# A change to a kernel

A Trainium2 kernel in Tile for eight cores. Each change is traced through the code before it is run; then its result is given, and at the end why.

## The kernel

This version passes the check below.

~~~python
import concourse.bass as bass
from concourse import mybir
from concourse.libnrt import PhysicalAddress, get_dma_mask_from_physical
from concourse.masks import make_identity
from concourse.replica_groups import logical_to_physical_core_id
BF = mybir.dt.bfloat16
F16 = mybir.dt.float16
F32 = mybir.dt.float32
U16 = mybir.dt.uint16
ALU = mybir.AluOpType
ACT = mybir.ActivationFunctionType
AX = mybir.AxisListType
WOFF = 130.0
AOFF = 1536.0
EPS = 1e-5
def input_shard_spec():
    ax = ("core_a", "core_b", "hbm")
    return {
        "x": (None, ax, None),
        "ctx_2048": (None, ax, None),
        "L0_xattn_ssm_kernel": (ax, None),
        "L0_xattn_D": (ax,),
    }
def kernel(tc, ins, outs):
    with tc.sbuf_pool(name="sb", bufs=1) as sb, \
            tc.psum_pool(name="psA", bufs=4) as psA, \
            tc.psum_pool(name="psT", bufs=2) as psT, \
            tc.psum_pool(name="psB", bufs=1) as psB:
        with tc.manual_schedule():
            y, every, col, cc = body(tc, ins, sb, psA, psT, psB)
        finish(tc, outs[0], y, every, col, cc)
def body(tc, ins, sb, psA, psT, psB):
    nc = tc.nc
    V, S, G, T = nc.vector, nc.scalar, nc.gpsimd, nc.tensor
    def st(shape, dt, name):
        return sb.tile(shape, dt, name=name)
    kp = st([1, 2, 384], BF, "kp")
    xr = st([128, 256], BF, "xr")
    kr = st([128, 256], BF, "kr")
    gg = st([128, 4], BF, "gg")
    M = st([128, 2, 256], BF, "M")
    wT = [st([128, 2, 1024], BF, "wgT"), st([128, 2, 1024], BF, "wuT"), st([128, 8, 256], BF, "wdT")]
    wnames = ["L0_ffn_w_gate", "L0_ffn_w_up", "L0_ffn_w_down"]
    ident = st([128, 128], BF, "ident")
    G.dma_start(out=kr[:], in_=ins["ctx_2048"][:, :, :].rearrange("b m l -> m b l"))
    make_identity(nc, ident[:])
    G.dma_start(out=gg[:, 2:4], in_=ins["L0_xattn_D"][:].partition_broadcast(128))
    def load_w(k, hf):
        nc.sync.dma_start_transpose(out=wT[k][:, :, hf * 512:(hf + 1) * 512],
                                    in_=ins[wnames[k]][hf * 512:(hf + 1) * 512, :])
    V.memset(kp[:, :, 0:128], 0.0)
    nc.sync.dma_start(out=xr[:], in_=ins["x"][:, :, :].rearrange("b m l -> m b l"))
    nc.sync.dma_start(out=kp[0:1, :, 128:384], in_=ins["L0_xattn_ssm_kernel"][:, :].unsqueeze(0))
    nc.sync.dma_start(out=gg[:, 0:1], in_=ins["g_xattn"][:].partition_broadcast(128))
    load_w(0, 0)
    kap = kp[:, :, :]
    for h in range(2):
        nc.sync.dma_start(out=M[:, h, :], in_=bass.AP(
            kap.tensor, kap.offset + 128 + 384 * h, [list(kap.ap[0]), [-1, 128], [1, 256]]))
    load_w(0, 1)
    load_w(1, 0)
    load_w(1, 1)
    for hf in range(2):
        nc.sync.dma_start_transpose(out=wT[2][:, :, hf * 128:(hf + 1) * 128],
                                    in_=ins[wnames[2]][hf * 128:(hf + 1) * 128, :])
    identh = st([128, 128], F16, "identh")
    ones = st([128, 128], F32, "ones")
    cst = st([128, 5], F32, "cst")
    onec = st([128, 1], BF, "onec")
    negc = st([128, 1], BF, "negc")
    tg = st([128, 2], F32, "tg")
    wu_ = st([128, 1], F32, "wu_")
    dsc = st([128, 2], F32, "dsc")
    C = st([128, 2, 257], BF, "C")
    Dd = st([128, 2, 128], BF, "Dd")
    wsrc = st([128, 512], BF, "wsrc")
    V.memset(cst[:, 0:1], -0.5)
    V.memset(cst[:, 1:2], -WOFF)
    V.memset(cst[:, 2:3], -AOFF)
    V.memset(cst[:, 3:4], AOFF)
    V.memset(cst[:, 4:5], WOFF)
    S.activation(wu_[:], cst[:, 0:1], ACT.Sigmoid)
    V.memset(wsrc[:], 0.0)
    V.memset(negc[:], -WOFF)
    V.memset(onec[:], 1.0)
    V.memset(ones[:], 1.0 / 262144.0)
    V.memset(C[:], -1.0 / 256.0)
    V.memset(C[:, :, 256:257], 1.0 / 256.0)
    misc = psB.tile([128, 16], F32, name="misc")
    def warm(n, cols=128):
        wrm = psA.tile([128, 512], F32, name="Y", tag="Y")
        for _ in range(n):
            T.matmul(wrm[:, 0:cols], lhsT=wsrc[:, 0:128], rhs=wsrc[:, 0:cols], start=True, stop=True)
    warm(6, 256)
    s6 = st([128, V.BN_STATS_DIM], F32, "s6")
    mv1 = st([128, V.BN_AGGR_DIM], F32, "mv1")
    rs1 = st([128, 1], F32, "rs1")
    rt1 = st([128, 1], F32, "rt1")
    kT = st([128, 2, 128], BF, "kT")
    xTr = st([128, 2, 128], BF, "xTr")
    qT = st([128, 2, 128], BF, "qT")
    qn = st([128, 256], BF, "qn")
    kv = st([128, 2, 2, 8, 8, 8], BF, "kv")
    for lb in range(2):
        V.tensor_tensor(out=C[:, lb, lb * 128:(lb + 1) * 128], in0=C[:, lb, lb * 128:(lb + 1) * 128], in1=ident[:], op=ALU.add)
    V.tensor_copy(identh[:], ident[:])
    V.bn_stats(s6[:], xr[:])
    xTp = psT.tile([128, 2, 128], BF, name="tp", tag="tp")
    for s in range(2):
        T.transpose(xTp[:, s, :], xr[:, s * 128:(s + 1) * 128], ident[:])
    warm(2)
    kTp = psT.tile([128, 2, 128], BF, name="tp", tag="tp")
    for s in range(2):
        T.transpose(kTp[:, s, :], kr[:, s * 128:(s + 1) * 128], ident[:])
    V.bn_aggr(mv1[:], s6[:])
    V.tensor_copy(xTr[:], xTp[:])
    S.copy(kT[:], kTp[:])
    S.activation(tg[:, 0:1], gg[:, 0:1], ACT.Tanh)
    S.copy(dsc[:], gg[:, 2:4])
    for hh in range(2):
        S.activation(Dd[:, hh, :], ident[:], ACT.Copy, scale=dsc[:, hh:hh + 1])
    G.tensor_scalar(out=rs1[:], in0=mv1[:, 1:2], scalar1=1.0, scalar2=EPS, op0=ALU.mult, op1=ALU.add)
    G.tensor_tensor(out=rs1[:], in0=rs1[:], in1=cst[:, 0:1], op=ALU.pow)
    G.tensor_tensor(out=rt1[:], in0=rs1[:], in1=tg[:, 0:1], op=ALU.mult)
    warm(4)
    def mk_kv(E, s, h):
        a = kT[:, s, h * 64:(h + 1) * 64].rearrange("p (i b) -> p i b", i=8)
        E.tensor_tensor(
            out=kv[:, s, h], in0=a.unsqueeze(2).to_broadcast([128, 8, 8, 8]),
            in1=a.unsqueeze(1).to_broadcast([128, 8, 8, 8]), op=ALU.mult)
    x1 = psB.tile([128, 257], F32, name="x1")
    mk_kv(V, 0, 0)
    for s in range(2):
        T.matmul(x1[:], lhsT=xTr[:, s, :], rhs=C[:, s, :], start=(s == 0), stop=False)
    V.tensor_scalar(out=qn[:], in0=xr[:], scalar1=mv1[:, 0:1], scalar2=rt1[:], op0=ALU.subtract, op1=ALU.mult)
    mk_kv(V, 0, 1)
    mk_kv(G, 1, 1)
    G.dma_start(out=gg[:, 1:2], in_=ins["g_ffn"][:].partition_broadcast(128))
    every = st([128, 8, 256], BF, "every")
    P = st([128, 2, 8, 2, 64], BF, "P")
    Y = {}
    qTp = psT.tile([128, 2, 128], BF, name="tp", tag="tp")
    warm(6)
    for s in range(2):
        T.transpose(qTp[:, s, :], qn[:, s * 128:(s + 1) * 128], ident[:])
    def y_mm(lb, h):
        Y[lb, h] = psA.tile([128, 8, 8, 8], F32, name="Y", tag="Y")
        T.matmul(Y[lb, h][:], lhsT=Dd[:, h, :], rhs=kv[:, lb, h], start=True, stop=False)
        if lb:
            T.matmul(Y[1, h][:], lhsT=M[:, h, 128:256], rhs=kv[:, 0, h], start=False, stop=False)
        T.matmul(Y[lb, h][:], lhsT=M[:, h, 0:128], rhs=kv[:, lb, h], start=False, stop=True)
    y_mm(0, 0)
    y_mm(0, 1)
    part = st([128, 6], F32, "part")
    junk = st([128, 2048], BF, "junk")
    junk2 = st([128, 256], BF, "junk2")
    wq = [st([128, 2, 1024], BF, "wgq"), st([128, 2, 1024], BF, "wuq"), st([128, 8, 256], BF, "wdq")]
    ws = [st([128, 1], F32, f"ws{k}") for k in range(3)]
    wi = [st([128, 1], F32, f"wi{k}") for k in range(3)]
    wv = [st([128, 2048], BF, f"wv{k}") for k in range(3)]
    wa = st([128, 1024], BF, "wa")
    wflat = [wT[k][:].rearrange("p a b -> p (a b)") for k in range(3)]
    qflat = [wq[k][:].rearrange("p a b -> p (a b)") for k in range(3)]
    def absum(k, hf):
        n = wT[k].shape[2] // 2
        a = wT[k][:, :, hf * n:(hf + 1) * n]
        o = junk[:, hf * 1024:(hf + 1) * 1024].rearrange("p (a b) -> p a b", a=a.shape[1])
        S.activation(o, a, ACT.Abs, accum_out=part[:, 2 * k + hf:2 * k + hf + 1])
    def tot_mm(k):
        T.matmul(misc[:, 2 * k:2 * k + 2], lhsT=ones[:], rhs=part[:, 2 * k:2 * k + 2], start=True, stop=True)
    def tot_scale(k):
        V.tensor_scalar(out=ws[k][:], in0=misc[:, 2 * k:2 * k + 1], scalar1=misc[:, 2 * k + 1:2 * k + 2], scalar2=EPS,
                        op0=ALU.add, op1=ALU.add)
    def tot_recip(k):
        V.reciprocal(wi[k][:], ws[k][:])
    def round_(k, E=None, lo=0, hi=2048):
        (E or V).tensor_scalar(out=wv[k][:, lo:hi], in0=wflat[k][:, lo:hi], scalar1=wi[k][:], scalar2=WOFF, op0=ALU.mult, op1=ALU.add)
    def clip_(k, E=None, c=None, n=None):
        o, i = wq[k][:], wv[k][:].rearrange("p (a b) -> p a b", a=2)
        if c is not None:
            o, i = o[:, c, :], i[:, c, :]
        else:
            o, i = o[:, :, n * 512:(n + 1) * 512], i[:, :, n * 512:(n + 1) * 512]
        (E or V).tensor_scalar(out=o, in0=i, scalar1=WOFF - 1, scalar2=WOFF + 1, op0=ALU.max, op1=ALU.min)
    def qmult(lb, h, i0=0, i1=8, src=None):
        q = qT[:, lb, h * 64:(h + 1) * 64].rearrange("p (i b) -> p i b", i=8)[:, i0:i1]
        V.tensor_tensor(out=P[:, lb, i0:i1, h, :].rearrange("p i (j b) -> p i j b", j=8),
                        in0=(src if src is not None else Y[lb, h])[:, i0:i1],
                        in1=q.unsqueeze(2).to_broadcast([128, i1 - i0, 8, 8]), op=ALU.mult)
    def x1_mm(lb, i0=0, i1=8, last=False):
        for i in range(i0, i1):
            T.matmul(x1[:], lhsT=P[:, lb, i].rearrange("p h x -> p (h x)"), rhs=C[:, lb, :],
                     start=False, stop=(last and i == i1 - 1))
    absum(0, 0)
    V.tensor_copy(qT[:], qTp[:])
    mk_kv(V, 1, 0)
    y_mm(1, 0)
    y_mm(1, 1)
    qmult(0, 0)
    absum(0, 1)
    tot_mm(0)
    qmult(0, 1)
    x1_mm(0)
    qmult(1, 0, 0, 5)
    absum(1, 0)
    tot_scale(0)
    qmult(1, 1, 0, 5)
    tot_recip(0)
    round_(0, G, 0, 1024)
    x1_mm(1, 0, 5)
    qmult(1, 0, 5, 8)
    qmult(1, 1, 5, 8)
    round_(0, V, 1024, 2048)
    clip_(0, c=1)
    x1_mm(1, 5, 8, last=True)
    absum(1, 1)
    rs2 = st([128, 1], F32, "rs2")
    ssq = st([128, 1], F32, "ssq")
    mean = st([128, 1], F32, "mean")
    x1s = st([128, 256], F32, "x1s")
    am = st([128, 1], F32, "am")
    am2 = st([128, 1], F32, "am2")
    a2 = st([128, 1], F32, "a2")
    sx = st([128, 1], F32, "sx")
    xq = st([128, 256], F16, "xq")
    xT = st([128, 2, 128], BF, "xT")
    V.tensor_reduce(out=am[:], in_=x1[:, 0:256], axis=AX.X, op=ALU.max, apply_absolute_value=True)
    V.tensor_scalar(out=am2[:], in0=am[:], scalar1=EPS ** 1.5, scalar2=1.0 / 127.0, op0=ALU.max, op1=ALU.mult)
    V.reciprocal(a2[:], am2[:])
    S.activation(junk2[:], x1[:, 0:256], ACT.Square, accum_out=ssq[:])
    absum(2, 0)
    V.tensor_scalar(out=xq[:], in0=x1[:, 0:256], scalar1=a2[:], scalar2=AOFF, op0=ALU.mult, op1=ALU.add)
    tot_mm(1)
    tot_scale(1)
    clip_(0, c=0)
    warm(16)
    xqp = psT.tile([128, 2, 128], F16, name="tp", tag="tp")
    for s in range(2):
        T.transpose(xqp[:, s, :], xq[:, s * 128:(s + 1) * 128], identh[:])
    tot_recip(1)
    V.tensor_scalar(out=xT[:], in0=xqp[:], scalar1=AOFF, scalar2=None, op0=ALU.subtract)
    warm(2)
    G.tensor_scalar(out=rs2[:], in0=ssq[:], scalar1=1.0 / 256.0, scalar2=EPS, op0=ALU.mult, op1=ALU.add)
    G.tensor_tensor(out=rs2[:], in0=rs2[:], in1=cst[:, 0:1], op=ALU.pow)
    round_(1)
    fg = st([128, 1], F32, "fg")
    fu = st([128, 1], F32, "fu")
    fi = st([128, 1], F32, "fi")
    cu = st([128, 1], F32, "cu")
    bg = st([128, 1], F32, "bg")
    G.tensor_tensor(out=sx[:], in0=am2[:], in1=rs2[:], op=ALU.mult)
    G.tensor_tensor(out=fg[:], in0=sx[:], in1=ws[0][:], op=ALU.mult)
    for c in range(2):
        T.matmul(misc[:, 8:9], lhsT=xT[:, c, :], rhs=negc[:], start=(c == 0), stop=(c == 1))
    S.activation(bg[:], misc[:, 8:9], ACT.Identity, scale=fg[:])
    S.copy(cu[:], misc[:, 8:9])
    G.tensor_tensor(out=fu[:], in0=sx[:], in1=ws[1][:], op=ALU.mult)
    h = st([128, 2, 512], F32, "h")
    sig = st([128, 2, 512], F32, "sig")
    gps, ups = [], []
    def ffn_mm(k, n, lst):
        p = psA.tile([128, 512], F32, name="Y", tag="Y")
        for c in range(2):
            T.matmul(p[:], lhsT=xT[:, c, :], rhs=wq[k][:, c, n * 512:(n + 1) * 512], start=(c == 0), stop=(c == 1))
        lst.append(p)
    ffn_mm(0, 0, gps)
    ffn_mm(0, 1, gps)
    S.activation(sig[:, 0, :], gps[0][:], ACT.Sigmoid, bias=bg[:], scale=fg[:])
    clip_(1, n=0)
    clip_(1, n=1)
    S.activation(sig[:, 1, :], gps[1][:], ACT.Sigmoid, bias=bg[:], scale=fg[:])
    ffn_mm(1, 0, ups)
    V.tensor_scalar(out=wa[:].bitcast(U16).rearrange("p (a b) -> p a b", a=8), in0=wT[2][:, :, 128:256].bitcast(U16),
                    scalar1=0x7FFF, scalar2=None, op0=ALU.bitwise_and)
    ffn_mm(1, 1, ups)
    for k in range(8):
        T.matmul(misc[:, 6:7], lhsT=wa[:, k * 128:(k + 1) * 128], rhs=onec[:], start=(k == 0), stop=(k == 7))
    S.copy(part[:, 5:6], misc[:, 6:7])
    tot_mm(2)
    S.activation(tg[:, 1:2], gg[:, 1:2], ACT.Tanh)
    S.copy(mean[:], x1[:, 256:257])
    S.activation(x1s[:], x1[:, 0:256], ACT.Identity, bias=mean[:])
    hm = st([128, 2], F32, "hm")
    hs = st([128, 1], F32, "hs")
    ah = st([128, 1], F32, "ah")
    fl = st([128, 1], F32, "fl")
    V.reciprocal(fi[:], fu[:])
    G.tensor_scalar(out=fl[:], in0=fi[:], scalar1=EPS, scalar2=1.0, op0=ALU.mult, op1=ALU.mult)
    for n in range(2):
        V.scalar_tensor_tensor(out=h[:, n, :], in0=ups[n][:], scalar=cu[:], in1=sig[:, n, :], op0=ALU.add, op1=ALU.mult)
    tot_scale(2)
    tot_recip(2)
    round_(2, G, 0, 1024)
    S.activation(wv[2][:, 1024:2048], wflat[2][:, 1024:2048], ACT.Identity, scale=wi[2][:], bias=cst[:, 4:5])
    V.tensor_reduce(out=hm[:, 0:1], in_=h[:].rearrange("p a b -> p (a b)"), axis=AX.X, op=ALU.max, apply_absolute_value=True)
    V.tensor_scalar(out=hs[:], in0=hm[:, 0:1], scalar1=fl[:], scalar2=1.0 / 127.0, op0=ALU.max, op1=ALU.mult)
    V.reciprocal(ah[:], hs[:])
    for hf in range(2):
        S.activation(qflat[2][:, hf * 1024:(hf + 1) * 1024], wv[2][:, hf * 1024:(hf + 1) * 1024], ACT.Sign, bias=cst[:, 1:2])
    col = tc.collective(replica_groups=[list(range(8))], shared_outs=[every[:]], sems=1)
    cc = col.__enter__()
    c1 = st([128, 1], F32, "c1")
    c2 = st([128, 1], F32, "c2")
    c3 = st([128, 1], F32, "c3")
    G.tensor_tensor(out=c1[:], in0=fu[:], in1=ws[2][:], op=ALU.mult)
    G.tensor_tensor(out=c2[:], in0=c1[:], in1=tg[:, 1:2], op=ALU.mult)
    G.tensor_tensor(out=c3[:], in0=c2[:], in1=hs[:], op=ALU.mult)
    hq = st([128, 8, 128], F16, "hq")
    hT = st([128, 8, 128], BF, "hT")
    dn = psB.tile([128, 257], F32, name="x1")[:, 0:256]
    V.tensor_scalar(out=hq[:, 0:4, :].rearrange("p a b -> p (a b)"), in0=h[:, 0, :], scalar1=ah[:], scalar2=AOFF,
                    op0=ALU.mult, op1=ALU.add)
    V.tensor_scalar(out=hq[:, 4:8, :].rearrange("p a b -> p (a b)"), in0=h[:, 1, :], scalar1=ah[:], scalar2=AOFF,
                    op0=ALU.mult, op1=ALU.add)
    warm(30)
    for n in range(2):
        hp = psT.tile([128, 4, 128], F16, name="tp", tag="tp")
        for k in range(4):
            T.transpose(hp[:, k, :], hq[:, n * 4 + k, :], identh[:])
        V.tensor_scalar(out=hT[:, n * 4:(n + 1) * 4, :], in0=hp[:], scalar1=AOFF, scalar2=None, op0=ALU.subtract)
    for c in range(8):
        T.matmul(dn, lhsT=hT[:, c, :], rhs=wq[2][:, c, :], start=(c == 0), stop=(c == 7))
    y = st([128, 256], BF, "y")[:]
    V.scalar_tensor_tensor(out=y, in0=dn, scalar=c3[:], in1=x1s[:], op0=ALU.mult, op1=ALU.add)
    return y, every, col, cc
def finish(tc, out, y, every, col, cc):
    nc = tc.nc
    ov = out[:, :, :].rearrange("b (r m) l -> m b r l", r=8)
    (recv,) = cc.sems
    for arm in tc.SwitchCoreId([mybir.EngineType.Pool, mybir.EngineType.SP], n=128):
        me = arm.logical % 8
        cores = [PhysicalAddress.from_phys(logical_to_physical_core_id(arm.logical - me + r, 0), node_id=0)
                 for r in range(8)]
        masks = [get_dma_mask_from_physical(p.phys, cores[0].phys) for p in cores]
        cc.remote_dma(every[:, me, :], y, remote_sem=recv, pid=cores[0].pnc, routing_id=cores[0].rid,
                      dma_engine_mask=masks[me])
        if me == 0:
            cc.wait_inc(recv, sum(bin(m).count("1") for m in masks), acquire=[every[:]])
            nc.sync.dma_start(out=ov, in_=every[:])
    col.__exit__(None, None, None)
~~~

## The check

Each version is built for the chip and then run in the instruction-level simulator with its race detector on. The run must end, and the outputs must be finite and agree with the reference within bounds. A version can fail by a data race, a semaphore race, a deadlock, NaN or inf, wrong values, a read of memory that it has not written, or a refusal by the build. The simulator fills memory that was never written with NaN and refuses most reads of bytes that still belong to an earlier tile. Tile gives a tile its slot at its first write; tiles of one tag take their slots in the order in which the code first writes them, while other ready work may be reordered; a deadlock over slots is found when the kernel is built.

## Change 1, to the kernel above

~~~diff
--- before.py
+++ after.py
@@ -34,7 +34,7 @@
     V, S, G, T = nc.vector, nc.scalar, nc.gpsimd, nc.tensor
     def st(shape, dt, name):
         return sb.tile(shape, dt, name=name)
-    kp = st([1, 2, 384], BF, "kp")
+    kp = st([1, 384], BF, "kp")
     xr = st([128, 256], BF, "xr")
     kr = st([128, 256], BF, "kr")
     gg = st([128, 4], BF, "gg")
@@ -42,27 +42,32 @@
     wT = [st([128, 2, 1024], BF, "wgT"), st([128, 2, 1024], BF, "wuT"), st([128, 8, 256], BF, "wdT")]
     wnames = ["L0_ffn_w_gate", "L0_ffn_w_up", "L0_ffn_w_down"]
     ident = st([128, 128], BF, "ident")
+    kern = ins["L0_xattn_ssm_kernel"]
+    kern0 = kern[:, :]
+    kap = kp[:, :]
+    V.memset(kp[:, 0:128], 0.0)
+    nc.sync.dma_start(out=xr[:], in_=ins["x"][:, :, :].rearrange("b m l -> m b l"))
     G.dma_start(out=kr[:], in_=ins["ctx_2048"][:, :, :].rearrange("b m l -> m b l"))
+    S.dma_start(out=kp[0:1, 128:384], in_=kern[0:1, :])
+    S.dma_start(out=gg[:, 2:4], in_=ins["L0_xattn_D"][:].partition_broadcast(128))
+    mr = st([128, 256], BF, "mr")
+    G.dma_start(out=mr[:], in_=bass.AP(kern0.tensor, kern0.offset + 129, [[1, 128], [1, 256]]))
     make_identity(nc, ident[:])
-    G.dma_start(out=gg[:, 2:4], in_=ins["L0_xattn_D"][:].partition_broadcast(128))
+    mask = st([128, 128], BF, "mask")
+    V.memset(mask[:], 1.0)
+    G.affine_select(out=mask[:], in_=mask[:], compare_op=ALU.is_ge, fill=0.0, base=0,
+                    pattern=[[1, 128]], channel_multiplier=-1)
+    G.dma_start(out=gg[:, 0:1], in_=ins["g_xattn"][:].partition_broadcast(128))
     def load_w(k, hf):
-        nc.sync.dma_start_transpose(out=wT[k][:, :, hf * 512:(hf + 1) * 512],
-                                    in_=ins[wnames[k]][hf * 512:(hf + 1) * 512, :])
-    V.memset(kp[:, :, 0:128], 0.0)
-    nc.sync.dma_start(out=xr[:], in_=ins["x"][:, :, :].rearrange("b m l -> m b l"))
-    nc.sync.dma_start(out=kp[0:1, :, 128:384], in_=ins["L0_xattn_ssm_kernel"][:, :].unsqueeze(0))
-    nc.sync.dma_start(out=gg[:, 0:1], in_=ins["g_xattn"][:].partition_broadcast(128))
+        n = 128 if k == 2 else 512
+        nc.sync.dma_start_transpose(out=wT[k][:, :, hf * n:(hf + 1) * n],
+                                    in_=ins[wnames[k]][hf * n:(hf + 1) * n, :])
     load_w(0, 0)
-    kap = kp[:, :, :]
-    for h in range(2):
-        nc.sync.dma_start(out=M[:, h, :], in_=bass.AP(
-            kap.tensor, kap.offset + 128 + 384 * h, [list(kap.ap[0]), [-1, 128], [1, 256]]))
+    nc.sync.dma_start(out=M[:, 0, :], in_=bass.AP(kap.tensor, kap.offset + 128, [list(kap.ap[0]), [-1, 128], [1, 256]]))
     load_w(0, 1)
-    load_w(1, 0)
-    load_w(1, 1)
-    for hf in range(2):
-        nc.sync.dma_start_transpose(out=wT[2][:, :, hf * 128:(hf + 1) * 128],
-                                    in_=ins[wnames[2]][hf * 128:(hf + 1) * 128, :])
+    for k in range(1, 3):
+        for hf in range(2):
+            load_w(k, hf)
     identh = st([128, 128], F16, "identh")
     ones = st([128, 128], F32, "ones")
     cst = st([128, 5], F32, "cst")
@@ -74,6 +79,7 @@
     C = st([128, 2, 257], BF, "C")
     Dd = st([128, 2, 128], BF, "Dd")
     wsrc = st([128, 512], BF, "wsrc")
+    xch = st([128, 128], BF, "xch")
     V.memset(cst[:, 0:1], -0.5)
     V.memset(cst[:, 1:2], -WOFF)
     V.memset(cst[:, 2:3], -AOFF)
@@ -105,52 +111,66 @@
         V.tensor_tensor(out=C[:, lb, lb * 128:(lb + 1) * 128], in0=C[:, lb, lb * 128:(lb + 1) * 128], in1=ident[:], op=ALU.add)
     V.tensor_copy(identh[:], ident[:])
     V.bn_stats(s6[:], xr[:])
+    V.bn_aggr(mv1[:], s6[:])
+    V.tensor_scalar(out=rt1[:], in0=mv1[:, 1:2], scalar1=EPS, scalar2=None, op0=ALU.add)
+    G.tensor_tensor(out=rs1[:], in0=rt1[:], in1=cst[:, 0:1], op=ALU.pow)
+    kTp = psT.tile([128, 2, 128], BF, name="tp", tag="tp")
+    for s in range(2):
+        T.transpose(kTp[:, s, :], kr[:, s * 128:(s + 1) * 128], ident[:])
     xTp = psT.tile([128, 2, 128], BF, name="tp", tag="tp")
     for s in range(2):
         T.transpose(xTp[:, s, :], xr[:, s * 128:(s + 1) * 128], ident[:])
-    warm(2)
-    kTp = psT.tile([128, 2, 128], BF, name="tp", tag="tp")
-    for s in range(2):
-        T.transpose(kTp[:, s, :], kr[:, s * 128:(s + 1) * 128], ident[:])
-    V.bn_aggr(mv1[:], s6[:])
-    V.tensor_copy(xTr[:], xTp[:])
-    S.copy(kT[:], kTp[:])
+    warm(3)
+    S.copy(xch[:], ident[:, ::-1])
+    Mp = psA.tile([128, 512], F32, name="Y", tag="Y")
+    T.matmul(Mp[:, 0:256], lhsT=xch[:], rhs=mr[:], start=True, stop=False)
+    V.tensor_copy(kT[:], kTp[:])
+    S.copy(dsc[:], gg[:, 2:4])
+    for hh in (1, 0):
+        S.activation(Dd[:, hh, :], ident[:], ACT.Copy, scale=dsc[:, hh:hh + 1])
+    T.matmul(Mp[:, 0:128], lhsT=ident[:], rhs=Dd[:, 1, :], start=False, stop=True)
+    S.copy(M[:, 1, 128:256], Mp[:, 128:256])
+    S.copy(xTr[:], xTp[:])
     S.activation(tg[:, 0:1], gg[:, 0:1], ACT.Tanh)
-    S.copy(dsc[:], gg[:, 2:4])
-    for hh in range(2):
-        S.activation(Dd[:, hh, :], ident[:], ACT.Copy, scale=dsc[:, hh:hh + 1])
-    G.tensor_scalar(out=rs1[:], in0=mv1[:, 1:2], scalar1=1.0, scalar2=EPS, op0=ALU.mult, op1=ALU.add)
-    G.tensor_tensor(out=rs1[:], in0=rs1[:], in1=cst[:, 0:1], op=ALU.pow)
-    G.tensor_tensor(out=rt1[:], in0=rs1[:], in1=tg[:, 0:1], op=ALU.mult)
-    warm(4)
     def mk_kv(E, s, h):
         a = kT[:, s, h * 64:(h + 1) * 64].rearrange("p (i b) -> p i b", i=8)
         E.tensor_tensor(
             out=kv[:, s, h], in0=a.unsqueeze(2).to_broadcast([128, 8, 8, 8]),
             in1=a.unsqueeze(1).to_broadcast([128, 8, 8, 8]), op=ALU.mult)
     x1 = psB.tile([128, 257], F32, name="x1")
-    mk_kv(V, 0, 0)
-    for s in range(2):
-        T.matmul(x1[:], lhsT=xTr[:, s, :], rhs=C[:, s, :], start=(s == 0), stop=False)
-    V.tensor_scalar(out=qn[:], in0=xr[:], scalar1=mv1[:, 0:1], scalar2=rt1[:], op0=ALU.subtract, op1=ALU.mult)
     mk_kv(V, 0, 1)
-    mk_kv(G, 1, 1)
+    mk_kv(G, 0, 0)
+    mk_kv(G, 1, 0)
     G.dma_start(out=gg[:, 1:2], in_=ins["g_ffn"][:].partition_broadcast(128))
+    V.tensor_scalar(out=qn[:], in0=xr[:], scalar1=mv1[:, 0:1], scalar2=rs1[:], op0=ALU.subtract, op1=ALU.mult)
+    V.tensor_tensor(out=M[:, 1, 0:128], in0=Mp[:, 0:128], in1=mask[:], op=ALU.mult)
+    mk_kv(V, 1, 1)
     every = st([128, 8, 256], BF, "every")
     P = st([128, 2, 8, 2, 64], BF, "P")
     Y = {}
+    def y_new(lb, h):
+        Y[lb, h] = psA.tile([128, 8, 8, 8], F32, name="Y", tag="Y")
+    def y_d(lb, h, start):
+        T.matmul(Y[lb, h][:], lhsT=Dd[:, h, :], rhs=kv[:, lb, h], start=start, stop=False)
+    def y_off(h, start):
+        T.matmul(Y[1, h][:], lhsT=M[:, h, 128:256], rhs=kv[:, 0, h], start=start, stop=False)
+    def y_m(lb, h, start=False):
+        T.matmul(Y[lb, h][:], lhsT=M[:, h, 0:128], rhs=kv[:, lb, h], start=start, stop=True)
+    y_new(0, 1)
     qTp = psT.tile([128, 2, 128], BF, name="tp", tag="tp")
-    warm(6)
     for s in range(2):
         T.transpose(qTp[:, s, :], qn[:, s * 128:(s + 1) * 128], ident[:])
-    def y_mm(lb, h):
-        Y[lb, h] = psA.tile([128, 8, 8, 8], F32, name="Y", tag="Y")
-        T.matmul(Y[lb, h][:], lhsT=Dd[:, h, :], rhs=kv[:, lb, h], start=True, stop=False)
-        if lb:
-            T.matmul(Y[1, h][:], lhsT=M[:, h, 128:256], rhs=kv[:, 0, h], start=False, stop=False)
-        T.matmul(Y[lb, h][:], lhsT=M[:, h, 0:128], rhs=kv[:, lb, h], start=False, stop=True)
-    y_mm(0, 0)
-    y_mm(0, 1)
+    y_m(0, 1, True)
+    y_new(1, 1)
+    y_off(1, True)
+    y_m(1, 1)
+    for s in range(2):
+        T.matmul(x1[:], lhsT=xTr[:, s, :], rhs=C[:, s, :], start=(s == 0), stop=False)
+    y_new(0, 0)
+    y_d(0, 0, True)
+    y_m(0, 0)
+    y_new(1, 0)
+    y_off(0, True)
     part = st([128, 6], F32, "part")
     junk = st([128, 2048], BF, "junk")
     junk2 = st([128, 256], BF, "junk2")
@@ -192,28 +212,29 @@
             T.matmul(x1[:], lhsT=P[:, lb, i].rearrange("p h x -> p (h x)"), rhs=C[:, lb, :],
                      start=False, stop=(last and i == i1 - 1))
     absum(0, 0)
-    V.tensor_copy(qT[:], qTp[:])
-    mk_kv(V, 1, 0)
-    y_mm(1, 0)
-    y_mm(1, 1)
-    qmult(0, 0)
+    V.tensor_scalar(out=qT[:], in0=qTp[:], scalar1=tg[:, 0:1], scalar2=None, op0=ALU.mult)
+    qmult(0, 1)
+    qmult(0, 0, 0, 4)
+    x1_mm(0, 0, 2)
+    y_d(1, 0, False)
+    y_m(1, 0)
+    qmult(0, 0, 4, 8)
+    x1_mm(0, 2, 8)
+    qmult(1, 1)
     absum(0, 1)
+    qmult(1, 0, 0, 5)
+    x1_mm(1, 0, 2)
     tot_mm(0)
-    qmult(0, 1)
-    x1_mm(0)
-    qmult(1, 0, 0, 5)
-    absum(1, 0)
+    x1_mm(1, 2, 5)
+    qmult(1, 0, 5, 8)
     tot_scale(0)
-    qmult(1, 1, 0, 5)
     tot_recip(0)
     round_(0, G, 0, 1024)
-    x1_mm(1, 0, 5)
-    qmult(1, 0, 5, 8)
-    qmult(1, 1, 5, 8)
     round_(0, V, 1024, 2048)
+    x1_mm(1, 5, 8, last=True)
+    absum(1, 0)
+    absum(1, 1)
     clip_(0, c=1)
-    x1_mm(1, 5, 8, last=True)
-    absum(1, 1)
     rs2 = st([128, 1], F32, "rs2")
     ssq = st([128, 1], F32, "ssq")
     mean = st([128, 1], F32, "mean")
@@ -231,15 +252,19 @@
     absum(2, 0)
     V.tensor_scalar(out=xq[:], in0=x1[:, 0:256], scalar1=a2[:], scalar2=AOFF, op0=ALU.mult, op1=ALU.add)
     tot_mm(1)
+    warm(10)
+    xqp = psT.tile([128, 2, 128], F16, name="tp", tag="tp")
+    for s in range(2):
+        T.transpose(xqp[:, s, :], xq[:, s * 128:(s + 1) * 128], identh[:])
+    clip_(0, c=0)
     tot_scale(1)
-    clip_(0, c=0)
-    warm(16)
-    xqp = psT.tile([128, 2, 128], F16, name="tp", tag="tp")
-    for s in range(2):
-        T.transpose(xqp[:, s, :], xq[:, s * 128:(s + 1) * 128], identh[:])
+    V.tensor_scalar(out=wa[:].bitcast(U16).rearrange("p (a b) -> p a b", a=8), in0=wT[2][:, :, 128:256].bitcast(U16),
+                    scalar1=0x7FFF, scalar2=None, op0=ALU.bitwise_and)
     tot_recip(1)
     V.tensor_scalar(out=xT[:], in0=xqp[:], scalar1=AOFF, scalar2=None, op0=ALU.subtract)
-    warm(2)
+    for k in range(8):
+        T.matmul(misc[:, 6:7], lhsT=wa[:, k * 128:(k + 1) * 128], rhs=onec[:], start=(k == 0), stop=(k == 7))
+    S.copy(part[:, 5:6], misc[:, 6:7])
     G.tensor_scalar(out=rs2[:], in0=ssq[:], scalar1=1.0 / 256.0, scalar2=EPS, op0=ALU.mult, op1=ALU.add)
     G.tensor_tensor(out=rs2[:], in0=rs2[:], in1=cst[:, 0:1], op=ALU.pow)
     round_(1)
@@ -255,48 +280,44 @@
     S.activation(bg[:], misc[:, 8:9], ACT.Identity, scale=fg[:])
     S.copy(cu[:], misc[:, 8:9])
     G.tensor_tensor(out=fu[:], in0=sx[:], in1=ws[1][:], op=ALU.mult)
-    h = st([128, 2, 512], F32, "h")
+    h = st([128, 1024], F16, "h")
+    ha = st([128, 1024], F16, "ha")
     sig = st([128, 2, 512], F32, "sig")
     gps, ups = [], []
+    hs = st([128, 1], F32, "hs")
+    ah = st([128, 1], F32, "ah")
+    fl = st([128, 1], F32, "fl")
     def ffn_mm(k, n, lst):
         p = psA.tile([128, 512], F32, name="Y", tag="Y")
         for c in range(2):
             T.matmul(p[:], lhsT=xT[:, c, :], rhs=wq[k][:, c, n * 512:(n + 1) * 512], start=(c == 0), stop=(c == 1))
         lst.append(p)
     ffn_mm(0, 0, gps)
+    tot_mm(2)
     ffn_mm(0, 1, gps)
     S.activation(sig[:, 0, :], gps[0][:], ACT.Sigmoid, bias=bg[:], scale=fg[:])
     clip_(1, n=0)
+    tot_scale(2)
     clip_(1, n=1)
+    tot_recip(2)
+    V.reciprocal(fi[:], fu[:])
     S.activation(sig[:, 1, :], gps[1][:], ACT.Sigmoid, bias=bg[:], scale=fg[:])
     ffn_mm(1, 0, ups)
-    V.tensor_scalar(out=wa[:].bitcast(U16).rearrange("p (a b) -> p a b", a=8), in0=wT[2][:, :, 128:256].bitcast(U16),
-                    scalar1=0x7FFF, scalar2=None, op0=ALU.bitwise_and)
     ffn_mm(1, 1, ups)
-    for k in range(8):
-        T.matmul(misc[:, 6:7], lhsT=wa[:, k * 128:(k + 1) * 128], rhs=onec[:], start=(k == 0), stop=(k == 7))
-    S.copy(part[:, 5:6], misc[:, 6:7])
-    tot_mm(2)
+    G.tensor_scalar(out=fl[:], in0=fi[:], scalar1=EPS, scalar2=1.0 / 127.0, op0=ALU.mult, op1=ALU.mult)
+    round_(2, G, 0, 1024)
+    for n in range(2):
+        V.scalar_tensor_tensor(out=h[:, n * 512:(n + 1) * 512], in0=ups[n][:], scalar=cu[:], in1=sig[:, n, :],
+                               op0=ALU.add, op1=ALU.mult)
+    S.activation(wv[2][:, 1024:2048], wflat[2][:, 1024:2048], ACT.Identity, scale=wi[2][:], bias=cst[:, 4:5])
+    V.tensor_scalar(out=ha[:].bitcast(U16), in0=h[:].bitcast(U16), scalar1=0x7FFF, scalar2=None, op0=ALU.bitwise_and)
+    V.tensor_scalar(out=ha[:], in0=ha[:], scalar1=1.0 / 127.0, scalar2=fl[:], op0=ALU.mult, op1=ALU.max, accum_out=hs[:])
+    V.reciprocal(ah[:], hs[:])
+    for hf in range(2):
+        S.activation(qflat[2][:, hf * 1024:(hf + 1) * 1024], wv[2][:, hf * 1024:(hf + 1) * 1024], ACT.Sign, bias=cst[:, 1:2])
     S.activation(tg[:, 1:2], gg[:, 1:2], ACT.Tanh)
     S.copy(mean[:], x1[:, 256:257])
     S.activation(x1s[:], x1[:, 0:256], ACT.Identity, bias=mean[:])
-    hm = st([128, 2], F32, "hm")
-    hs = st([128, 1], F32, "hs")
-    ah = st([128, 1], F32, "ah")
-    fl = st([128, 1], F32, "fl")
-    V.reciprocal(fi[:], fu[:])
-    G.tensor_scalar(out=fl[:], in0=fi[:], scalar1=EPS, scalar2=1.0, op0=ALU.mult, op1=ALU.mult)
-    for n in range(2):
-        V.scalar_tensor_tensor(out=h[:, n, :], in0=ups[n][:], scalar=cu[:], in1=sig[:, n, :], op0=ALU.add, op1=ALU.mult)
-    tot_scale(2)
-    tot_recip(2)
-    round_(2, G, 0, 1024)
-    S.activation(wv[2][:, 1024:2048], wflat[2][:, 1024:2048], ACT.Identity, scale=wi[2][:], bias=cst[:, 4:5])
-    V.tensor_reduce(out=hm[:, 0:1], in_=h[:].rearrange("p a b -> p (a b)"), axis=AX.X, op=ALU.max, apply_absolute_value=True)
-    V.tensor_scalar(out=hs[:], in0=hm[:, 0:1], scalar1=fl[:], scalar2=1.0 / 127.0, op0=ALU.max, op1=ALU.mult)
-    V.reciprocal(ah[:], hs[:])
-    for hf in range(2):
-        S.activation(qflat[2][:, hf * 1024:(hf + 1) * 1024], wv[2][:, hf * 1024:(hf + 1) * 1024], ACT.Sign, bias=cst[:, 1:2])
     col = tc.collective(replica_groups=[list(range(8))], shared_outs=[every[:]], sems=1)
     cc = col.__enter__()
     c1 = st([128, 1], F32, "c1")
@@ -308,9 +329,9 @@
     hq = st([128, 8, 128], F16, "hq")
     hT = st([128, 8, 128], BF, "hT")
     dn = psB.tile([128, 257], F32, name="x1")[:, 0:256]
-    V.tensor_scalar(out=hq[:, 0:4, :].rearrange("p a b -> p (a b)"), in0=h[:, 0, :], scalar1=ah[:], scalar2=AOFF,
+    V.tensor_scalar(out=hq[:, 0:4, :].rearrange("p a b -> p (a b)"), in0=h[:, 0:512], scalar1=ah[:], scalar2=AOFF,
                     op0=ALU.mult, op1=ALU.add)
-    V.tensor_scalar(out=hq[:, 4:8, :].rearrange("p a b -> p (a b)"), in0=h[:, 1, :], scalar1=ah[:], scalar2=AOFF,
+    V.tensor_scalar(out=hq[:, 4:8, :].rearrange("p a b -> p (a b)"), in0=h[:, 512:1024], scalar1=ah[:], scalar2=AOFF,
                     op0=ALU.mult, op1=ALU.add)
     warm(30)
     for n in range(2):
~~~

### Trace

1. Hunks in order.
- `kp` becomes `[1, 384]`, and only kernel row 0 goes through it.
- Loads are spread over queues. New tiles are `mr` (128 overlapping rows of the kernel in DRAM) and `mask`. `load_w` now covers k=2 as well.
- New tile `xch`.
- The front is reordered. `rt1` is now var+eps and `rs1` its power. `Mp` (tag Y) builds M for head 1, kT/xTr swap engines, and `tg` leaves the q scale.
- `mk_kv` calls are redistributed, and `y_mm` splits into `y_new/y_d/y_off/y_m`.
- The Y, qmult, x1 and absum order changes, and `tg` is multiplied in at `qT`.
- The `wa` block and the `misc[:,6:7]` group move up, and `warm(16)` becomes `warm(10)`.
- `h` becomes fp16, `ha` is new, and the absolute maximum comes from `accum_out=hs`. `fl` absorbs 1/127, and the scale-2 chain moves earlier.
- `hq` reads the flat `h`.

2. Head 0 Toeplitz. The source is `kap.offset + 128` with steps `[-1,128],[1,256]`, so indices run from 128-127=1 to 128+255=383, inside 384. Columns 0:128 come from `V.memset(kp[:, 0:128], 0.0)` and 128:384 from `S.dma_start(out=kp[0:1, 128:384], in_=kern[0:1, :])`. All bytes are written, with values kern[0, c-p], or 0 for c<p, as before.

3. Head 1: does `mr` stay in bounds, and does the matmul give the same matrix? `kern0.offset + 129` with `[[1,128],[1,256]]` reaches 129+127+255=511. The local kernel is 2×256=512 elements, so the last is legal. `mr[p,c]=k[129+p+c]`. `xch` is the reversed identity, so `Mp[i,c]=mr[127-i,c]=k[256+c-i]`, which is kern[1,c-i] for c≥i. For c<i it is a finite tail of row 0. A shift by one would spoil every value; p=0,c=127 gives k[256], and row i=127, c=127 is the diagonal, so the shift is right.

4. Mask. `affine_select` with `pattern=[[1,128]]`, `channel_multiplier=-1`, `is_ge` keeps 1 where c-p≥0 and fills 0 elsewhere. The tile is first written by `V.memset(mask[:], 1.0)`. The product `M[:, 1, 0:128] = Mp[:,0:128]*mask` clears the row-0 tail. Columns 128:256 have c-i≥1, so no mask is needed there and `S.copy(M[:, 1, 128:256], ...)` is complete.

5. PSUM bits of `Mp`. The first matmul covers 0:256 with start=True; the second adds `ident.T @ Dd1`, the diagonal D, to 0:128 with start=False. The Trainium skill's PSUM page says a matmul without `first_mm` adds where the bit is set, and the first matmul set them. Columns 128:256 never get their own stop. That page also says `last_mm` has no observable effect and a synchronised mid-group read is allowed. The stop at 0:128 precedes the copy anyway.
M1's diagonal becomes bf16(k0+D), a relative error of about 2^-9, on the order of the rounding `P` already takes. ScalarE and VectorE both read this bank; Tile's bank tracker serialises them.

6. Is D applied once to each head? Head 1 uses `y_m(0,1,True)` and `y_off(1,True); y_m(1,1)` with D inside M. Head 0 uses `y_d(0,0,True); y_m(0,0)` and `y_off(0,True); y_d(1,0,False); y_m(1,0)`. Each Y has exactly one start, first in its own bank. All four `kv` blocks are written: VectorE (0,1),(1,1); GpSimd (0,0),(1,0).

7. Tag Y, four slots, by first write: warm 0, warm(3) 1, Mp 2, Y01 3, Y11 0, Y00 1, Y10 2. Y10 needs both readers of Mp. The ScalarE copy waits only for PE's two Mp matmuls, and the VectorE multiply follows kT, kv01 and qn, none of which needs Y10. Next come warm(10) 3, gps0 1, gps1 0, ups0 2, ups1 3 and warm(30) 1. Y01 was read by `qmult(0, 1)` before warm(10) needs its slot. No cycle here.

8. Tag tp, two slots: kTp, xTp, qTp, xqp, hp, hp. qTp waits for `V.tensor_copy(kT[:], kTp[:])`, which VectorE issues before `qn`. xqp waits for `S.copy(xTr[:], xTp[:])`, early. Banks: 4+2+2=8.

9. Engine cycles at the front. PE waits for `xch`, `mr`, `Dd1`, then `qn`. ScalarE goes xch, dsc, Dd, then waits for Mp. VectorE's `qn` waits for GpSimd's `pow`, issued before GpSimd's kv work, which itself waits for VectorE's earlier kT copy. GpSimd's affine_select waits only for an early memset. Each edge points backwards.

10. Q scale. `rs1=(var+eps)^-0.5`, and `tg[:,0:1]` is one broadcast gate, so applying it after the transpose gives the same product with one extra bf16 rounding. `tanh` is on ScalarE before the `qT` read.

11. x1 accumulation. `x1_mm(0,0,2)` needs P rows 0–1: head 1 from `qmult(0,1)`, head 0 from `qmult(0,0,0,4)`. Rows 2–7 follow `qmult(0,0,4,8)`. For lb=1, rows 0–4 follow `qmult(1,1)` and `qmult(1,0,0,5)`, and rows 5–7 the last piece. That makes 16 terms, with one start and one stop in x1's own bank.

12. `misc` starts clear a whole bank's bits. The `[:,6:7]` chain k=0..7 is contiguous on PE, then the `[:,8:9]` pair, then `tot_mm(2)`. No other start falls inside an open chain, and cleared bits leave data readable. `part[:,4]` comes from `absum(2,0)` and `part[:,5]` from the ScalarE copy, both before `tot_mm(2)`.
VectorE writes `wa` before `xT`, so PE's chain is not waiting for something behind it. `tot_scale(2)` waits for PE after `ffn_mm(0,0)`, which needs only `wq[0]` and `xT`.

13. fp16 `h`: overflow? |u| is at most 256·127=32512 and sigmoid is at most 1, below 65504. `ha` is made by clearing the sign bit with 16-bit views, then scaled by 1/127; `fl` enters as `scalar2` with `op1=ALU.max`. Does `accum_out` give a maximum or a sum? A sum would inflate hs. The op follows `op1=ALU.max`, as the code is evidently written; the Trainium skill does not state which op the accumulator takes. Under the reading that op1 reduces, hs = max(max|h|/127, EPS·fi/127), which equals the old value whether `fl` acts per element or as the seed. This is an open dependency on the builder. `hs` is F32, so the accumulation target is not low precision. fp16 keeps 11 significant bits against 8-bit quantisation, so only a few ties can shift.

14. Legality of moved DMAs. The DMA page says HWDGE cannot cast. `L0_xattn_D` moves from GpSimd to ScalarE's queue; its dtype is not printed. Other inputs (`x`, kernel, `g_xattn`) already went to BF tiles through sync without a cast, so the inputs appear to be bf16. A 32-bit D would be refused, but nothing printed suggests one. All transposes stay on the one sync queue, so no second transposing stream arises.

15. End of body. `x1s` moves behind the Sign activations on ScalarE; `dn` takes x1's single slot after that read. ScalarE waits for nothing from `dn`, so this is delay only. `c2` reads `tg[:,1:2]` after its `Tanh`, and `finish` is untouched.

16. Weighing. No certain fault appears. The riskiest new access is the reversed Toeplitz build: the maximum index 511, the mask and the single D addition settle it. Residual risks are the accumulator's op, the dtype of D and extra rounding. The forecast is a pass.

Verdict before the run: it passes the check (chance of passing: 83 in 100).

### Result

The version passed the check.

## Why change 1 passed

A near version read memory that it had not written, or went out of bounds:

~~~text
concourse.bass_interp.WorkerFailure: Worker process crashed during simulation: 1 (exit code 1), 2 (exit code 1), 3 (exit code 1), 4 (exit code 1), 5 (exit code 1), 6 (exit code 1), 7 (exit code 1), 8 (exit code 1)
Worker 1 raised RuntimeError: Attempt to read data for sbuf tensor xch_150 (id: 28) accessed memory that's uninitialized
(The other workers' errors are in this exception's `raised`, and on stderr.)
~~~

From that version to this one:

~~~diff
--- before.py
+++ after.py
@@ -122,8 +122,8 @@
         T.transpose(xTp[:, s, :], xr[:, s * 128:(s + 1) * 128], ident[:])
     warm(3)
+    S.copy(xch[:], ident[:, ::-1])
     Mp = psA.tile([128, 512], F32, name="Y", tag="Y")
     T.matmul(Mp[:, 0:256], lhsT=xch[:], rhs=mr[:], start=True, stop=False)
     V.tensor_copy(kT[:], kTp[:])
-    S.copy(xch[:], ident[:, ::-1])
     S.copy(dsc[:], gg[:, 2:4])
     for hh in (1, 0):
~~~

The tile that the near version broke is `xch`, the reversed identity that turns `mr` into head 1's Toeplitz block. It has one writer, `S.copy(xch[:], ident[:, ::-1])`, and one reader, `T.matmul(Mp[:, 0:256], lhsT=xch[:], rhs=mr[:], start=True, stop=False)`, on different engines. Tile records dependencies by walking the accesses in code order, so a read is held for a write only if the write is coded earlier.

The passing version puts the copy before the matmul, and PE waits for ScalarE. In the near version the same copy stands after the matmul and after `V.tensor_copy(kT[:], kTp[:])`. No earlier write exists to wait for, and the copy becomes a write ordered after the read. All eight workers crashed; worker 1's message names "sbuf tensor xch_150" as read while uninitialized. The message names the tile; the moved line is the whole difference.

The remaining arithmetic agrees. `kern0.offset + 129` with `[[1, 128], [1, 256]]` ends at element 511 of 512. The mask clears c<p in columns 0:128, and D enters head 1 once, through `Dd[:, 1, :]`. `Mp` has one start, and its second matmul adds on columns the first wrote, as the Trainium skill's PSUM page states. This is a simulator pass; the chip was not run.

The trace in hindsight. The forecast was right. Step 9 came nearest to the deciding point: "PE waits for `xch`", with ScalarE writing it first. It did not quote the copy standing before the matmul, the order that creates this wait. Step 3 used `xch` as the reversed identity without asking when it is written, and step 16 credited index 511, the mask and the single D addition instead.

Step 12 is false in "`ffn_mm(0,0)`, which needs only `wq[0]` and `xT`". Its tile also needs a free Y slot, here the one that step 7 gives to Y00, free after `qmult(0, 0, 4, 8)`.

Step 13's reading of `accum_out` as a maximum rested on a guess about the builder, and step 14's dtype of `L0_xattn_D` on an unprinted fact; the pass settles both for this check.

To carry over. When a change adds a tile that one engine writes and another reads, find its first write and check that it stands before the first read in the code, since Tile makes the reader wait only for writes coded earlier.
